# A change to a kernel

A Trainium2 kernel in raw Bass. Each change is traced through the code before it is run; then its result is given, and at the end why.

## The inputs

From the reference program:

~~~python
kernel_name = 'mk_hybrid_d2_jaxref_r8_174a96'
~~~

The reference program's inputs, by name, type and shape:

~~~text
L0_attn_a_x: float32 [2, 1024, 128]
L0_attn_a_Wq: float32 [1024, 128]
L0_attn_a_Wk: float32 [256, 128]
L0_attn_a_Wv: float32 [256, 128]
L0_attn_a_Wo: float32 [128, 1024]
L0_attn_a_qA: float32 [8, 128]
L0_attn_a_qB: float32 [1024, 8]
L0_attn_a_kA: float32 [8, 128]
L0_attn_a_kB: float32 [256, 8]
L0_attn_a_vA: float32 [8, 128]
L0_attn_a_vB: float32 [256, 8]
L0_attn_a_oA: float32 [8, 1024]
L0_attn_a_oB: float32 [128, 8]
L0_attn_b_Wq: float32 [128, 128]
L0_attn_b_bq: float32 [128]
L0_attn_b_Wk: float32 [128, 128]
L0_attn_b_bk: float32 [128]
L0_attn_b_Wv: float32 [128, 128]
L0_attn_b_bv: float32 [128]
L0_attn_b_Wo: float32 [128, 128]
L0_attn_b_bo: float32 [128]
L0_ffn_gate_query: float32 [16, 128]
L0_ffn_log_temp: float32 []
L0_ffn_w1: float32 [16, 128, 512]
L0_ffn_b1: float32 [16, 512]
L0_ffn_w2: float32 [16, 512, 128]
L0_ffn_b2: float32 [16, 128]
L1_attn_a_Wq: float32 [128, 128]
L1_attn_a_Wk: float32 [128, 128]
L1_attn_a_Wv: float32 [128, 128]
L1_attn_a_Wo: float32 [128, 128]
L1_attn_b_time_decay: float32 [128]
L1_attn_b_time_first: float32 [128]
L1_attn_b_time_mix_k: float32 [1, 1, 128]
L1_attn_b_time_mix_v: float32 [1, 1, 128]
L1_attn_b_time_mix_r: float32 [1, 1, 128]
L1_attn_b_W_key: float32 [128, 128]
L1_attn_b_W_value: float32 [128, 128]
L1_attn_b_W_receptance: float32 [128, 128]
L1_attn_b_W_output: float32 [128, 128]
L1_ffn_ln1_w: float32 [128]
L1_ffn_c_attn_w: float32 [128, 384]
L1_ffn_c_proj_w: float32 [128, 128]
L1_ffn_ln2_w: float32 [128]
L1_ffn_router_w: float32 [128, 8]
L1_ffn_w1: float32 [128, 2048]
L1_ffn_w2: float32 [2048, 128]
~~~

## The kernel

This version passes the check below. Parts that the changes do not touch are left out, as marked.

~~~python
from contextlib import ExitStack, contextmanager
import concourse.bass as bass
from concourse import mybir
import numpy as np
F32 = mybir.dt.float32
U32 = mybir.dt.uint32
BF16 = mybir.dt.bfloat16
F32R = mybir.dt.float32r
ALU = mybir.AluOpType
ACT = mybir.ActivationFunctionType
AX = mybir.AxisListType.X
P = 128
B, T = 2, 1024
NT = T // P
TT = B * NT
N = B * T
HALF = 512
MASKED = -1.0e30
NQ, NKV, HD, RANK = 16, 4, 64, 8
# ... lines 20 to 26 left out
EXP_AND_LN = 6
# ... lines 28 to 39 left out
def phase(S, n_sems):
    sems = S.pool[:n_sems]
    with S.nc.Block() as block:
        yield block, sems
    nums = [s.num for s in sems]
    S.nc.multi_engine_barrier(list(S.nc.engines), sems_to_clear=range(min(nums), max(nums) + 1))
class Chain:
    def __init__(self, eng, sem):
        self.eng, self.sem, self.n = eng, sem, 0
    def mark(self, ins):
        self.n += 1
        ins.then_inc(self.sem, 1)
        return self.n
    def wait(self):
        self.eng.wait_ge(self.sem, self.n)
    def link(self, ins):
        self.mark(ins)
        self.wait()
def layer_norm(S, src, loads=(), casts=()):
    with phase(S, 10) as (block, (dve_done, var_ready, std_ready, xn_ready, tp_ready, tp_read, src_landed, constants_landed, landed,
# ... lines 60 to 62 left out
            def _(sp):
                for n, (to, at) in enumerate(loads):
                    sp.dma_start(to, at).then_inc((src_landed, constants_landed, landed)[min(n, 2)], 16)
                sp.wait_ge(src_landed, 16)
                sp.wait_ge(constants_landed, 16)
                sp.wait_ge(landed, 16 * (len(loads) - 2))
        @block.vector
        def _(dve):
            ch = Chain(dve, dve_done)
            if loads:
                dve.wait_ge(src_landed, 16)
            for t in range(TT):
                ch.mark(dve.bn_stats(S.stats[:, t, :], src[:, t, :]))
            ch.wait()
            for t in range(TT):
                ch.mark(dve.bn_aggr(S.mv[:, t, :], S.stats[:, t, :]))
            ch.wait()
            dve.tensor_scalar(S.rstd[:, 0, :], S.mv[:, :, 1], 1e-5, None, ALU.add).then_inc(var_ready, 1)
            dve.wait_ge(std_ready, 1)
            ch.link(dve.reciprocal(S.rstd[:, 0, :], S.rstd[:, 0, :]))
            for t in range(TT):
                dve.tensor_scalar(S.XN[:, t, :], src[:, t, :], S.mv[:, t, 0:1], S.rstd[:, 0, t:t + 1],
                                  ALU.subtract, ALU.mult).then_inc(xn_ready, 1)
            if loads:
                dve.wait_ge(constants_landed, 16)
            for to, at in casts:
                dve.tensor_copy(to, at).then_inc(cast, 1)
        @block.tensor
        def _(pe):
            if loads:
                pe.wait_ge(constants_landed, 16)
            for g in range(TT // 4):
                pe.wait_ge(xn_ready, 4 * g + 4)
                if g >= 2:
                    pe.wait_ge(tp_read, g - 1)
                for k in range(4):
                    t = pe.transpose(S.PS[:, g % 2, k * P:(k + 1) * P], S.XN[:, 4 * g + k, :], S.ident[:])
                t.then_inc(tp_ready, 1)
        @block.scalar
        def _(act):
            act.wait_ge(var_ready, 1)
            act.activation(S.rstd[:, 0, :], S.rstd[:, 0, :], ACT.Sqrt).then_inc(std_ready, 1)
            for g in range(TT // 4):
                act.wait_ge(tp_ready, g + 1)
                act.activation(S.XTf[:, g * HALF:(g + 1) * HALF], S.PS[:, g % 2, :], ACT.Copy).then_inc(tp_read, 1)
class Unit:
    def __init__(self, chains, dst, bias=None, add_scale=None, rows=P, func=None, scale=None,
                 row_bias=None):
        self.chains, self.dst, self.bias, self.add_scale, self.rows = chains, dst, bias, add_scale, rows
        self.func, self.scale, self.row_bias = func, scale, row_bias
def products(S, units):
    on_dve = [u.add_scale is not None or u.row_bias is not None or (n % 2 == 0 and u.func is None) for n, u in enumerate(units)]
    before = [sum(on_dve[:n + 1]) for n in range(len(units))]
    def used(u):
        return max(sl.stop for sl, _ in u.chains)
    with phase(S, 3) as (block, (bank_ready, dve_read, act_read)):
        @block.tensor
        def _(pe):
            for n, u in enumerate(units):
                if n >= 4:
                    if on_dve[n - 4]:
                        pe.wait_ge(dve_read, before[n - 4])
                    else:
                        pe.wait_ge(act_read, n - 3 - before[n - 4])
                for sl, chain in u.chains:
                    for i, (lhsT, rhs) in enumerate(chain):
                        m = pe.matmul(S.PS[0:u.rows, n % 4, sl], lhsT, rhs, start=i == 0, stop=i == len(chain) - 1)
                m.then_inc(bank_ready, 1)
        @block.vector
        def _(dve):
            for n, u in enumerate(units):
                if not on_dve[n]:
                    continue
                dve.wait_ge(bank_ready, n + 1)
                bank = S.PS[0:u.rows, n % 4, 0:used(u)]
                if u.add_scale is not None:
                    dve.scalar_tensor_tensor(u.dst, bank, u.add_scale, u.dst, ALU.mult, ALU.add).then_inc(dve_read, 1)
                elif u.row_bias is not None:
                    dve.tensor_tensor(u.dst.rearrange("p (t c) -> p t c", c=P), bank.rearrange("p (t c) -> p t c", c=P),
                                      u.row_bias.unsqueeze(1).to_broadcast([P, HALF // P, P]), ALU.add).then_inc(dve_read, 1)
                elif u.scale is not None:
                    dve.tensor_scalar(u.dst, bank, u.scale, None, ALU.mult).then_inc(dve_read, 1)
                elif u.bias is not None:
                    dve.tensor_scalar(u.dst, bank, u.bias, None, ALU.add).then_inc(dve_read, 1)
                else:
                    dve.tensor_copy(u.dst, bank).then_inc(dve_read, 1)
        @block.scalar
        def _(act):
            for n, u in enumerate(units):
                if on_dve[n]:
                    continue
                act.wait_ge(bank_ready, n + 1)
                bank = S.PS[0:u.rows, n % 4, 0:used(u)]
                act.activation(u.dst, bank, u.func or (ACT.Identity if u.bias is not None else ACT.Copy),
                               bias=u.bias if u.bias is not None else 0.0,
                               scale=u.scale if u.scale is not None else 1.0).then_inc(act_read, 1)
def channel_units(S, w, dst, src=None, bias=None, func=None, scale=None):
    src = S.XTf if src is None else src
    return [Unit([(slice(0, HALF), [(w, src[:, n * HALF:(n + 1) * HALF])])], dst[:, n * HALF:(n + 1) * HALF],
                 bias=bias, func=func, scale=scale) for n in range(N // HALF)]
def token_units(S, w, dst, src=None, add_scale=None, bias=None):
# ... lines 164 to 170 left out
def passage(S, src, turn=None, pre=(), add=None, post=None, wcol=None, Y=None, to=None, loads=(), split=None):
    G, PS, eps = TT // 4, S.PS, 1e-5
# ... lines 173 to 179 left out
    before = [sum(on_dve[:n + 1]) for n in range(len(units))]
# ... lines 181 to 184 left out
    to = to or (lambda g: S.XTf[:, g * HALF:(g + 1) * HALF])
    def four(x, g):
# ... lines 187 to 191 left out
    with phase(S, 19) as (block, (in_turned, in_copied, pre_ready, pre_read, stats_done, var_ready, std_ready, rstd_ready, y_done,
# ... lines 193 to 196 left out
            def _(sp):
                for dst, at in loads:
                    sp.dma_start(dst, at).then_inc(landed, 16)
                for i in range(3 if split else 0):
                    for n, w in enumerate((T, keys)):
                        sp.wait_ge(part_done, max(part_no[g, n, i] for g in range(2) if (g, n) in widths))
                        for home in homes(S, 0, n, i, keys, True):
                            sp.dma_start(home.rearrange("d h t -> h d t"), parts[:, n, i, 0:w]).then_inc(stored, 16)
                if loads:
                    sp.wait_ge(landed, 16 * len(loads))
                if split:
                    sp.wait_ge(stored, 16 * 9)
        @block.tensor
        def _(pe):
# ... lines 211 to 216 left out
            def first(g):
# ... lines 218 to 259 left out
        def _(act):
# ... lines 261 to 266 left out
            for g in range(G + 3):
# ... lines 268 to 273 left out
                if 0 <= g - 2 < G:
                    act.wait_ge(tp_ready, g - 1)
                    act.activation(to(g - 2), PS[:, g % 2, :], ACT.Copy, scale=1.0 if wcol is None else wcol).then_inc(tp_read, 1)
                if units and 0 <= g - 3 < G:
                    for n in range(per * (g - 3), per * (g - 2)):
                        if not on_dve[n]:
                            u = units[n]
                            act.wait_ge(post_ready, n + 1)
                            act.activation(u.dst, PS[:, 4 + n % 4, :], ACT.Copy,
                                           scale=u.scale if u.scale is not None else 1.0).then_inc(act_read, 1)
                    for k, n, i in part_order if split else ():
                        if (k, i) in (((0, 0),), ((1, 0), (0, 1)), ((0, 2), (1, 1)), ((1, 2),))[g - 3]:
                            if i == 0:
                                u, m = units[per * k + n], per * k + n
                                act.wait_ge(post_ready, m + 1)
                                act.activation(part(k, n, 0), PS[:, 4 + m % 4, 0:widths[k, n]], ACT.Copy,
                                               scale=u.scale if u.scale is not None else 1.0).then_inc(part_done, 1)
# ... lines 291 to 297 left out
        def _(dve):
            ch = Chain(dve, stats_done)
            for g in range(G + 1):
                if g < G:
                    tiles = range(4 * g, 4 * g + 4)
                    if pre:
                        dve.wait_ge(pre_ready, g + 1)
                        dve.scalar_tensor_tensor(four(src, g), PS[:, 2 + g % 2, :], pre[g].add_scale, four(src, g), ALU.mult,
                                                 ALU.add).then_inc(pre_read, 1)
# ... lines 307 to 311 left out
                    ch.wait()
                    for t in tiles:
                        ch.mark(dve.bn_aggr(S.mv[:, t, :], S.stats[:, t, :]))
                    ch.wait()
                    v = S.mv[:, 4 * g:4 * g + 4, 1]
                    if Y is not None:
                        ch.mark(dve.tensor_scalar(S.rstd[:, 1, 4 * g:4 * g + 4], v, 1 + eps, eps * eps, ALU.mult, ALU.add))
                        ch.wait()
                    dve.tensor_scalar(S.rstd[:, 0, 4 * g:4 * g + 4], v, eps, None, ALU.add).then_inc(var_ready, 1)
                if g >= 1:
# ... lines 322 to 325 left out
                    for t in range(4 * g - 4, 4 * g):
                        dve.tensor_scalar(S.XN[:, t, :], src[:, t, :], S.mv[:, t, 0:1], S.rstd[:, 0 if Y is None else 1, t:t + 1],
                                          ALU.subtract, ALU.mult).then_inc(xn_ready, 1)
            for n, u in enumerate(units):
                if split and n % per == per - 1 and n // per >= 2:
                    for k in [x for x in rest_no if x[0] == n // per - 2]:
                        dve.wait_ge(part_done, part_no[k[0], k[1], 1])
                        dve.tensor_tensor(rest(*k), rest(*k), part(*k, 1), ALU.subtract).then_inc(rest_done, 1)
                if on_dve[n]:
                    dve.wait_ge(post_ready, n + 1)
                    bank = PS[:, 4 + n % 4, :]
                    if divmod(n, per) in widths:
                        dve.wait_ge(part_done, part_no[n // per, n % per, 0])
                        dve.scalar_tensor_tensor(rest(*divmod(n, per)), bank[:, 0:widths[divmod(n, per)]],
                                                 u.scale if u.scale is not None else 1.0, part(*divmod(n, per), 0), ALU.mult,
                                                 ALU.subtract).then_inc(dve_read, 1)
                    elif u.row_bias is not None:
                        dve.tensor_tensor(u.dst.rearrange("p (t c) -> p t c", c=P), bank.rearrange("p (t c) -> p t c", c=P),
                                          u.row_bias.unsqueeze(1).to_broadcast([P, HALF // P, P]), ALU.add).then_inc(dve_read, 1)
# ... lines 345 to 347 left out
        def _(pool):
            for g in range(G if Y is not None else 0):
                pool.wait_ge(rstd_ready, g + 1)
                for t in range(4 * g, 4 * g + 4):
                    pool.tensor_scalar(Y[:, t, :], src[:, t, :], S.mv[:, t, 0:1], S.rstd[:, 0, t:t + 1],
                                       ALU.subtract, ALU.mult).then_inc(y_done, 1)
# ... lines 354 to 374 left out
def side_jobs(ng, nu, nk, use_max, lead):
# ... lines 376 to 379 left out
    if use_max:
        first, second = row_jobs(nk)
# ... lines 382 to 411 left out
def four_heads(S, Q, K, V, AO, nk, tri, use_max, SLOTS):
    units, PS, nu, ng = units_of(nk), S.PS, len(units_of(nk)), B * NH // 4
# ... lines 414 to 419 left out
    first, second = row_jobs(nk)
# ... lines 421 to 435 left out
        side, kt, _ = unit
# ... lines 437 to 446 left out
    with phase(S, 26) as (block, sems):
        (cols_ready, exp_done, masked, pv_done, evicted, job_ready, job_read, split_done, c_split, c_copied,
         summed, part_done, rest_done, zeroed, v_ready, ones_set, stored) = sems[:17]
# ... lines 450 to 459 left out
        def _(sp):
# ... lines 461 to 495 left out
            if use_max:
                for i in range(2):
                    sp.dma_start(S.Kst[64 * i + products_of:64 * i + rows_of_stack, :, :].rearrange("p s (n c) -> p (s n) c", c=P),
                                 S.ones_b[0:3, :].unsqueeze(1).to_broadcast([3, 2 * SLOTS * keys // P, P])).then_inc(ones_set, 16)
# ... lines 500 to 518 left out
        def _(pe):
# ... lines 520 to 543 left out
            def values(U):
# ... lines 545 to 548 left out
                if u == 0 and h0 == 0:
                    pe.wait_ge(v_ready, b + 1)
# ... lines 551 to 662 left out
        def _(act):
# ... lines 664 to 668 left out
            for s in range(1, total + LAG + 2):
# ... lines 670 to 672 left out
                for half in range(1 if U < total and narrow(U) else 2):
                    if U < total:
# ... lines 675 to 680 left out
                        if narrow(U):
                            act.activation(S.Pt[:, U % PBUFS, :, c0:HALF].rearrange("p (h a) c -> p a h c", a=2),
                                           PS[:, bank:bank + 2, 0:2 * (HALF - c0)].rearrange("p a (h c) -> p a h c", h=2),
                                           ACT.Exp).then_inc(exp_done, 1)
                            continue
                        act.activation(S.Pt[:, U % PBUFS, 2 * half:2 * half + 2, c0:HALF], PS[:, bank:bank + 2, c0:HALF], ACT.Exp).then_inc(exp_done, 1)
# ... lines 687 to 689 left out
        def _(pool):
# ... lines 691 to 693 left out
            for b in range(B):
                pool.tensor_copy(S.Vx[:, NT * b:NT * (b + 1), :, 0:HD8], V[:, b].rearrange("p t (h e) -> p t h e", e=HD8)).then_inc(v_ready, 1)
            for U in range(total):
                if use_max and U in second_batch:
                    i = second_batch[U]
                    for n in range(2 if i < 2 else 0):
                        pool.wait_ge(part_done, 2 * i + n + 1)
                        x = chunks[n]
                        pool.tensor_tensor(x, x, S.parts[:, n, i, 0:part_width[n]], ALU.subtract).then_inc(rest_done, 1)
# ... lines 703 to 709 left out
        def _(dve):
            own = Chain(dve, split_done)
# ... lines 712 to 726 left out
            for s, events in enumerate(steps):
# ... lines 728 to 730 left out
                if not use_max and s - 1 in second_batch:
                    i = second_batch[s - 1]
                    for n in range(2):
# ... lines 734 to 737 left out
                        if i < 2:
                            dve.wait_ge(part_done, 2 * i + n + 1)
                            dve.tensor_tensor(chunks[n], chunks[n], part, ALU.subtract).then_inc(rest_done, 1)
                for e in events:
# ... lines 742 to 772 left out
                    else:
# ... lines 774 to 777 left out
                        inv = S.rinv[:, out % 2]
                        dve.reciprocal(inv, bank[:, :, :, HD8]).then_inc(summed, 1)
                        dve.wait_ge(summed, out + 1)
                        t0 = NT * b + 4 * side
# ... lines 782 to 786 left out
        outer, S.ctx = S.ctx, ctx
        SLOTS = 4 if len(units_of(nk)) < 4 else 3
        S.Qst, S.Kst = S.sb("q_stack", [P, 2 * SLOTS, T], BF16), S.sb("k_stack", [P, 2 * SLOTS, P * nk(NT - 1)], BF16)
        S.Vx, S.parts = S.sb("v_ones", [P, TT, NH, 32]), S.sb("parts", [P, 2, 3, T], BF16)
        S.Pt, S.Oc, S.rinv = S.sb("probs", [P, PBUFS, 4, HALF]), S.sb("o_sum", [P, 2, HALF]), S.sb("sum_inv", [P, 2, 4, 4])
        S.nmax, S.cs, S.ct = S.sb("neg_max4", [P, 2, 4, 12]), S.sb("c_split4", [P, 2, 96], BF16), S.sb("c_turned4", [P, 2, P], BF16)
        AO = K.rearrange("p (t c) -> p t c", c=P)
        four_heads(S, Q, K, V.rearrange("p (b t c) -> p b t c", b=B, c=P), AO, nk, tri, use_max, SLOTS)
        S.ctx = outer
# ... lines 796 to 819 left out
def wide_heads(S, D, R):
    PS, total, x = S.PS, WINDOWS * STEPS, split_b(S.XTf)
# ... lines 822 to 858 left out
    with phase(S, 18) as (block, (rows_ready, max_done, exp_done, inv_done, pool_normed, act_normed, turned, act_copied,
# ... lines 860 to 864 left out
        def _(sp):
            for g in range(1, NKV):
                last = max(number[job] for job in order if job[0] in ("rope", "value") and job[1] == 2 * g - 1)
                sp.wait_ge(job_ready, last + 1)
                sp.dma_start(R.W[:], D["l0a_w"][g]).then_inc(w_loaded, 16)
                sp.dma_start(R.lb[:], D["l0a_lb"][g]).then_inc(w_loaded, 16)
                sp.wait_ge(job_ready, number["out", 2 * g - 1, 1] + 1)
                sp.dma_start(R.wo[:], D["l0a_wo"][g]).then_inc(o_loaded, 16)
                sp.dma_start(R.oa[:], D["l0a_oa"][g]).then_inc(o_loaded, 16)
# ... lines 874 to 952 left out
        def _(act):
# ... lines 954 to 958 left out
            for s in range(-1, total + NT + LATE + 2):
# ... lines 960 to 976 left out
                if 0 <= r < total and on_act(r):
                    act.wait_ge(inv_done, r + 1)
                    act.activation(R.Pr[:, r % RING, :], R.Pr[:, r % RING, :], ACT.Copy,
                                   scale=R.rinv4[:, r % 4:r % 4 + 1]).then_inc(act_normed, 1)
# ... lines 981 to 983 left out
        def _(dve):
            def turn_part(job, blocks):
                u = unit_no[job[1:]]
                for i in blocks:
                    src, to = slice(32 * i, 32 * i + 32), slice(32 * (i ^ 1), 32 * (i ^ 1) + 32)
                    ins = dve.scalar_tensor_tensor(R.t_sin[to, u % 3, :], PS[src, bank_of(job), :], scale_of(job),
                                                   R.sinT[src, job[2] % 2 * HALF:(job[2] % 2 + 1) * HALF], ALU.mult, ALU.mult)
                return ins
            def read(job):
                bank = bank_of(job)
                dve.wait_ge(job_ready, number[job] + 1)
                if job[0] == "lora":
# ... lines 996 to 999 left out
                    ins = dve.scalar_tensor_tensor(dst, PS[:, bank, 0:(448, 256)[part]], LORA_SCALE, dst, ALU.mult, ALU.add)
# ... lines 1001 to 1010 left out
                else:
                    _, w, part = job
                    t0 = NT * (w % B) + 4 * part
                    dst = S.X[:, t0:t0 + 4, :].rearrange("p t c -> p (t c)")
                    ins = dve.scalar_tensor_tensor(dst, PS[:, bank, :], 1.0, dst, ALU.mult, ALU.add)
# ... lines 1016 to 1043 left out
        def _(pool):
# ... lines 1045 to 1048 left out
            def low(u):
                pool.wait_ge(hi_done, u + 1)
                for rows, hi, lo in targets(u):
                    for own in (sums, rows_divided, lows):
                        if own.n:
                            own.wait()
# ... lines 1055 to 1080 left out
def attention_l0a(S, D, loads, casts):
    with ExitStack() as ctx:
        outer, S.ctx = S.ctx, ctx
        R = Wide(S)
        layer_norm(S, S.X, casts=casts, loads=loads[:2] + [
            (R.W[:], D["l0a_w"][0]), (R.lb[:], D["l0a_lb"][0]), (R.la[:], D["l0a_la"]), (R.cosT[:], D["rope_cos"]),
            (R.sinT[:], D["rope_sin"]), (R.wo[:], D["l0a_wo"][0]), (R.oa[:], D["l0a_oa"][0]), (R.ob[:], D["l0a_ob"])] + loads[2:])
        wide_heads(S, D, R)
        S.ctx = outer
def moe_l0(S, D, post, keys=None):
    with ExitStack() as ctx:
        outer, S.ctx = S.ctx, ctx
        tA, dA = S.sb("snk_t", [P, NT, B * E0]), S.sb("snk_d", [P, NT, B * E0])
        R = B * E0
# ... lines 1095 to 1115 left out
        PS = S.PS
        with phase(S, 13) as (block, (lg, dve_done, to_act, from_act, tp, bc, spread, landed, i_ready, i_copied, marked,
# ... lines 1118 to 1122 left out
            def _(sp):
                for q in range(4):
                    es = slice(4 * q, 4 * q + 4)
                    sp.dma_start(W1a[:, es, :] if q < 3 else W1b[:], D["l0f_w1"][q].rearrange("e p f -> p e f")).then_inc(landed, 16)
                    sp.dma_start(W2[:, es, :, :].rearrange("p e f c -> p (e f) c"),
                                 D["l0f_w2"][q].rearrange("e (f p) c -> p (e f) c", p=P)).then_inc(landed, 16)
                    for e in range(4 * q, 4 * q + 4):
                        sp.dma_start(b1[B * CAP * (e % 2):B * CAP * (e % 2 + 1), e // 2, :],
                                     D["l0f_b1"][e:e + 1, :].to_broadcast([B * CAP, DFF0])).then_inc(landed, 16)
                    for i in range(4):
                        sp.dma_start(b2[CAP * i:CAP * (i + 1), q, :],
                                     D["l0f_b2"][q, i:i + 1, :].to_broadcast([CAP, P])).then_inc(landed, 16)
                sp.wait_ge(landed, 16 * 10 * 4)
            @block.tensor
            def _(pe):
# ... lines 1138 to 1142 left out
                for it in range(SINK - 1):
# ... lines 1144 to 1146 left out
                    pe.matmul(psv, maxB[:].to_broadcast([R, P]), S.ident[0:R, 0:R], start=True, stop=True).then_inc(tp, 1)
# ... lines 1148 to 1168 left out
            def _(act):
                a = Chain(act, from_act)
                act.add_instruction(mybir.InstLoadActFuncSet(name=S.nc.get_next_instruction_name(), act_func_set_id=EXP_AND_LN,
                                                             engine=mybir.EngineType.Activation))
# ... lines 1173 to 1204 left out
            def _(dve):
# ... lines 1206 to 1218 left out
                for it in range(SINK):
                    ch.link(dve.tensor_reduce(mA[:], t3, AX, ALU.max))
                    dve.tensor_tensor(d3, t3, wide(mA), ALU.subtract).then_inc(to_act, 1)
# ... lines 1222 to 1233 left out
                    if it < SINK - 1:
# ... lines 1235 to 1237 left out
                        dve.tensor_tensor(dA[:], tA[:], tall(colmax[:]), ALU.subtract).then_inc(to_act, 1)
# ... lines 1239 to 1244 left out
                        dve.tensor_tensor(colw[:], colmax[:], psv, ALU.subtract).then_inc(to_act, 1)
                        k += 1
                        ch.wait()
# ... lines 1248 to 1253 left out
                    else:
                        dve.tensor_tensor(t3, t3, wide(mA), ALU.subtract).then_inc(bc, 1)
                        dve.wait_ge(tp, 3 * it + 1)
                for r in range(CAP // 8):
# ... lines 1258 to 1267 left out
                    if r < CAP // 8 - 1:
                        ch.link(ins)
                        ch.link(dve.match_replace(aB, v8, left, -3.0e38))
# ... lines 1271 to 1273 left out
                def spread_out(i, v, b):
                    es = slice(E0 * b, E0 * (b + 1))
                    dve.tensor_tensor(dg[:, i, es, :], v[:].unsqueeze(1).to_broadcast([R, E0, CAP]),
                                      S.ident[0:R, es].unsqueeze(2).to_broadcast([R, E0, CAP]), ALU.mult).then_inc(spread, 1)
# ... lines 1278 to 1289 left out
                for i, col in enumerate((idxc, gc)):
                    for s in range(NS):
# ... lines 1292 to 1294 left out
                        ch.link(dve.tensor_tensor_reduce(diag[:, i, :], row, S.ident[:], 1.0, 0.0, ALU.mult, ALU.add, col[:, s:s + 1]))
        PAIRS = E0 // 2
        with phase(S, 6) as (block, (up_ready, up_read, turned, gelu_done, eo_ready, eo_read)):
# ... lines 1298 to 1338 left out
            def _(act):
                for p in range(PAIRS):
                    act.wait_ge(turned, p + 1)
                    if p >= 4:
                        act.wait_ge(eo_ready, (p - 4) // 2 + 1)
                    act.activation(H[:, p % 4, :, :].rearrange("p f s -> p (f s)"), PS[:, 2 + p % 2, :],
                                   ACT.Gelu_apprx_tanh).then_inc(gelu_done, 1)
            @block.gpsimd
            def _(pool):
                for s in range(NS - POOL_SLOTS, NS):
                    pool.tensor_scalar(OHT[:, s, :], S.iota[:], idxc[:, s:s + 1], gc[:, s:s + 1],
                                       ALU.is_equal, ALU.mult)
            @block.vector
            def _(dve):
                def add_bias(q):
                    dve.wait_ge(eo_ready, q + 1)
                    dve.tensor_tensor(EO[:, :, q, :], PS[:, 4 + q % 2, 0:B * P].rearrange("p (b c) -> p b c", b=B),
                                      b2[:, q, :].unsqueeze(1).to_broadcast([P, B, P]), ALU.add).then_inc(eo_read, 1)
                for p in range(PAIRS):
                    dve.wait_ge(up_ready, p + 1)
                    if p >= 2:
                        dve.wait_ge(turned, p - 1)
                    dve.tensor_tensor(Hs[:, p % 2, :], PS[:, p % 2, :], b1[:, p, :], ALU.add).then_inc(up_read, 1)
                    if p < NS - POOL_SLOTS:
                        dve.tensor_scalar(OHT[:, p, :], S.iota[:], idxc[:, p:p + 1], gc[:, p:p + 1],
                                          ALU.is_equal, ALU.mult)
                    if p >= 4 and p % 2 == 0:
                        add_bias(p // 2 - 2)
                for q in range(PAIRS // 2 - 2, PAIRS // 2):
                    add_bias(q)
        units = []
        for b in range(B):
            for t4 in range(NT // 4):
# ... lines 1372 to 1374 left out
                t0 = b * NT + 4 * t4
                units.append(Unit(chains, S.X[:, t0:t0 + 4, :].rearrange("p t c -> p (t c)"), add_scale=1.0))
        parts = W2.rearrange("p e f c -> p (e f c)").bitcast(BF16)[:, 0:2 * 3 * T].rearrange("p (n i t) -> p n i t", n=2, i=3)
        passage(S, S.X, pre=units, post=post, split=keys and (parts, keys))
        S.ctx = outer
def attention_l0b(S, D):
    with ExitStack() as ctx:
        outer, S.ctx = S.ctx, ctx
        Q, K, V = S.qkv
        w, bias = S.w["L0_attn_b"], S.b_rows
        QKt = S.QKV[:, 0:2 * N].rearrange("p (i t c) -> p i t c", i=2, c=P)
        moe_l0(S, D, by_group(token_units(S, w["q"], QKt[:, 0], bias=bias[:, 0, :]), token_units(S, w["k"], QKt[:, 1], bias=bias[:, 1, :]),
                              token_units(S, w["v"], V.rearrange("p (t c) -> p t c", c=P), bias=bias[:, 2, :])))
        with ExitStack() as S.ctx:
            sq = S.sb("l0b_sq", [P, 4, NT, P])
            norm, half_bo = S.sb("l0b_norm", [P, 4, NT, NH]), S.sb("l0b_half_bo", [P, P])
            parts = S.sb("l0b_parts", [P, 2, 3, T], BF16)
            chunks = [(QKt[:, i, NT * b:NT * (b + 1), :], (Q, K)[i][:, b * T:(b + 1) * T]) for b in range(B) for i in range(2)]
            part_order = [(0, 0), (1, 0), (0, 1), (0, 2), (1, 1), (1, 2)]
            part_no = {x: k + 1 for k, x in enumerate(part_order)}
            with phase(S, 13) as (block, (squared, summed, rooted, inverse, done, divided, turned, copied, halved, part_done,
                                          q_rest, k_rest, stored)):
                @block.sync
                def _(sp):
                    for n, i in part_order:
                        sp.wait_ge(part_done, part_no[n, i])
                        for home in homes(S, 0, n, i, T, False):
                            sp.dma_start(home.rearrange("d h t -> h d t"), parts[:, n, i, :]).then_inc(stored, 16)
                    sp.wait_ge(stored, 16 * 11)
                @block.scalar
                def _(act):
                    for c, (x, out) in enumerate(chunks):
                        act.activation(sq[:, c], x, ACT.Square).then_inc(squared, 1)
                    for c in range(4):
                        act.wait_ge(summed, c + 1)
                        act.activation(norm[:, c], norm[:, c], ACT.Sqrt).then_inc(rooted, 1)
                    for c, (x, out) in enumerate(chunks):
                        act.wait_ge(turned, c + 1)
                        banks = S.PS[:, 2 * (c % 2):2 * (c % 2) + 2, :].rearrange("p a c -> p (a c)")
                        act.activation(out, banks, ACT.Copy).then_inc(copied, 1)
                        for n, i in (((0, 0),), ((1, 0), (0, 1)), ((0, 2), (1, 1)), ((1, 2),))[c]:
                            if i == 0:
                                act.wait_ge(copied, n + 1)
                            else:
                                act.wait_ge((q_rest, k_rest)[n], i)
                            act.activation(parts[:, n, i, :], chunks[n][1], ACT.Copy).then_inc(part_done, 1)
                @block.vector
                def _(dve):
                    ch = Chain(dve, done)
                    def total(c):
                        dve.wait_ge(squared, c + 1)
                        dve.tensor_reduce(norm[:, c], sq[:, c].rearrange("p t (h e) -> p t h e", e=HD8), AX,
                                          ALU.add).then_inc(summed, 1)
                    total(0)
                    for c, (x, out) in enumerate(chunks):
# ... lines 1430 to 1435 left out
                        dve.scalar_tensor_tensor(heads, heads, L0B_SCALE if c % 2 == 0 else 1.0,
                                                 norm[:, c].unsqueeze(3).to_broadcast([P, NT, NH, HD8]), ALU.mult,
                                                 ALU.mult).then_inc(divided, 1)
                    for i in range(2):
                        dve.wait_ge(part_done, part_no[1, i])
                        keys = chunks[1][1]
                        dve.tensor_tensor(keys, keys, parts[:, 1, i, :], ALU.subtract).then_inc(k_rest, 1)
                @block.tensor
                def _(pe):
                    for c, (x, out) in enumerate(chunks):
                        pe.wait_ge(divided, c + 1)
                        if c >= 2:
                            pe.wait_ge(copied, c - 1)
                        for t in range(NT):
                            m = pe.transpose(S.PS[:, 2 * (c % 2) + t // 4, t % 4 * P:(t % 4 + 1) * P], x[:, t, :], S.ident[:])
                        m.then_inc(turned, 1)
                @block.gpsimd
                def _(pool):
                    pool.tensor_scalar(half_bo[:], bias[:, 3, :], 0.5, None, ALU.mult).then_inc(halved, 1)
                    pool.wait_ge(halved, 1)
                    pool.tensor_tensor(S.X[:], S.X[:], half_bo[:].unsqueeze(1).to_broadcast([P, TT, P]), ALU.add)
                    for i in range(2):
                        pool.wait_ge(part_done, part_no[0, i])
                        queries = chunks[0][1]
                        pool.tensor_tensor(queries, queries, parts[:, 0, i, :], ALU.subtract).then_inc(q_rest, 1)
        S.ctx = ctx
        turn = narrow_attention(S, Q, K, V, lambda j: j + 1, "diag", False)
        passage(S, S.X, turn=turn, pre=token_units(S, w["o"], S.X, src=turn[1], add_scale=0.5))
        S.ctx = outer
def channel_qkv(S, q, k, v):
    Q, K, V = S.qkv
    return by_group(channel_units(S, q, Q, scale=HD8 ** -0.5), channel_units(S, k, K),
# ... lines 1468 to 1473 left out
def enter_l1(S, turn, pre):
    w = S.w["c_attn"]
    with ExitStack() as ctx:
        outer, S.ctx = S.ctx, ctx
        parts = S.sb("first_parts", [P, 2, 3, T], BF16)
        passage(S, S.X, turn=turn, pre=pre, Y=S.Y, wcol=S.ln1[:], post=channel_qkv(S, *(w[:, i * P:(i + 1) * P] for i in range(3))),
                split=(parts, T))
        S.ctx = outer
def block_l1(S, D):
    with ExitStack() as ctx:
        outer, S.ctx = S.ctx, ctx
# ... lines 1485 to 1489 left out
        passage(S, S.Y, turn=turn, pre=token_units(S, S.w["c_proj"], S.Y, src=turn[1], add_scale=1.0), wcol=S.ln2[:], loads=loads)
        moe_l1(S, W1, W2, S.Y)
        S.ctx = outer
def moe_l1(S, W1, W2, Y):
# ... lines 1494 to 1496 left out
    gate, g2 = S.sb("rt_g", [P, TT, E1]), S.sb("rt_g2", [P, TT, E1])
    H, PAIRS = S.sb("l1f_h", [P, 2, 4, N]), E1 // 2
    PS = S.PS
    psr = PS[:, 7, 0:TT * E1].rearrange("p (t e) -> p t e", e=E1)
    with phase(S, 8) as (block, (routed, shifted, exped, done, h_ready, gelu_done, y_ready, y_read)):
# ... lines 1502 to 1533 left out
        def _(act):
            for p in range(PAIRS):
                for u in range(16):
                    f, n = divmod(u, 4)
                    if p == 1 and u == 4:
                        act.wait_ge(shifted, 1)
                        act.activation(ex[:], lo[:], ACT.Exp).then_inc(exped, 1)
                    act.wait_ge(h_ready, 16 * p + u + 1)
                    if p >= 2 and u == 0:
                        act.wait_ge(y_ready, 8 * (p - 1))
                    act.activation(H[:, p % 2, f, n * HALF:(n + 1) * HALF], PS[:, u % 4, :], ACT.Gelu).then_inc(gelu_done, 1)
        @block.vector
        def _(dve):
            ch = Chain(dve, done)
            def wide(x):
                return x.to_broadcast([P, TT, E1])
            dve.wait_ge(routed, 1)
            ch.link(dve.tensor_reduce(mx[:], psr, AX, ALU.max))
            dve.tensor_tensor(lo[:], psr, wide(mx[:].unsqueeze(2)), ALU.subtract).then_inc(shifted, 1)
            dve.wait_ge(exped, 1)
            ch.link(dve.tensor_reduce(sm[:], ex[:], AX, ALU.add))
            ch.link(dve.reciprocal(sm[:], sm[:]))
            ch.link(dve.tensor_tensor(ex[:], ex[:], wide(sm[:].unsqueeze(2)), ALU.mult))
            for t in range(TT):
                ch.mark(dve.max(t8[:, t, :], ex[:, t, :]))
            ch.wait()
            for t in range(TT):
                ch.mark(dve.max_index(i8[:, t, :], t8[:, t, :], ex[:, t, :]))
            ch.wait()
            ch.link(dve.tensor_copy(if8[:], i8[:]))
            ch.link(dve.tensor_tensor(sm[:].unsqueeze(2), t8[:, :, 0:1], t8[:, :, 1:2], ALU.add))
            ch.link(dve.reciprocal(sm[:], sm[:]))
            ch.link(dve.tensor_tensor(t8[:, :, 0:2], t8[:, :, 0:2], sm[:].unsqueeze(2).to_broadcast([P, TT, 2]), ALU.mult))
            iota8 = S.iota[:, 0:E1].unsqueeze(1).to_broadcast([P, TT, E1])
            for i, g in enumerate((gate, g2)):
                ch.link(dve.tensor_tensor(g[:], wide(if8[:, :, i:i + 1]), iota8, ALU.is_equal))
                ch.link(dve.tensor_tensor(g[:], g[:], wide(t8[:, :, i:i + 1]), ALU.mult))
            ch.link(dve.tensor_tensor(gate[:], gate[:], g2[:], ALU.add))
            for u in range(8 * PAIRS):
                p, e, g = u // 8, u % 8 // 4, u % 4
                dve.wait_ge(y_ready, u + 1)
                if u >= 4:
                    dve.wait_ge(y_read, 4 * (u - 3))
                for k in range(4):
                    t = 4 * g + k
                    dve.scalar_tensor_tensor(Y[:, t, :], PS[:, 4 + u % 4, k * P:(k + 1) * P], gate[:, t, 2 * p + e:2 * p + e + 1],
                                             Y[:, t, :], ALU.mult, ALU.add).then_inc(y_read, 1)
def rwkv(S, D):
    with ExitStack() as ctx:
        outer, S.ctx = S.ctx, ctx
        T1 = T + 1
        Xs = S.sb("rw_x", [P, B, T1])
        O, Pn, Qn = (S.sb(f"rw_{x}", [P, B, T1]) for x in ("o", "pn", "qn"))
        Z, A, Bc, A2, B2 = (S.sb(f"rw_{x}", [P, B, T]) for x in ("z", "a", "bc", "a2", "b2"))
        num, den, inv, gate, out = (S.sb(f"rw_{x}", [P, B, T]) for x in ("num", "den", "inv", "gate", "out"))
        scaled, rest = S.sb("rw_scaled", [P, 3, 2, P]), S.sb("rw_rest", [P, 3])
        decay, neg_decay, neg_first = (S.sb(f"rw_{x}", [P, 1]) for x in ("decay", "neg_decay", "neg_first"))
        weights = [S.w["rwkv"][x] for x in "kvr"]
        passage(S, S.X, add=S.Y, to=lambda g: Xs[:, g // 2, 1 + g % 2 * HALF:1 + (g % 2 + 1) * HALF])
# ... lines 1593 to 1604 stand in the diff
                                          start=j == 0, stop=j == 1)
                    return m
# ... lines 1607 to 1613 stand in the diff
                for b in range(B):
                    pe.wait_ge(z_ready, b + 1)
                    project(2, 0, b).then_inc(r_ready, 1)
            @block.vector
            def _(dve):
                ch = Chain(dve, dve_done)
                ch.link(dve.tensor_scalar(rest[:], S.tmix[:], -1.0, 1.0, ALU.mult, ALU.add))
                for j, share in enumerate((S.tmix, rest)):
                    dve.tensor_scalar(scaled[:, 0, j, :], weights[0], share[:, 0:1], None, ALU.mult).then_inc(k_scaled, 1)
                dve.memset(O[:, :, 0:1], -1e38)
                dve.memset(Pn[:, :, 0:1], 0.0)
                dve.memset(Qn[:, :, 0:1], 0.0)
                dve.memset(Xs[:, :, 0:1], 0.0).then_inc(primed, 1)
# ... lines 1627 to 1658 stand in the diff
                act.wait_ge(dve_done, 1)
                for i in (1, 2):
                    for j, share in enumerate((S.tmix, rest)):
                        act.activation(scaled[:, i, j, :], weights[i], ACT.Copy, scale=share[:, i:i + 1]).then_inc(vr_scaled, 1)
                a.wait()
                act.wait_ge(decayed, 1)
# ... lines 1665 to 1677 stand in the diff
                        for c in range(B):
                            act.wait_ge(r_ready, c + 1)
                            act.activation(gate[:, c], banks(0, c), ACT.Sigmoid).then_inc(gated, 1)
        enter_l1(S, None, token_units(S, S.w["rwkv"]["o"], S.X, src=out.rearrange("p b t -> p (b t)"), add_scale=1.0))
        S.ctx = outer
SQUARES = ["l0b_q", "l0b_k", "l0b_v", "l0b_o", "l1a_q", "l1a_k", "l1a_v", "l1a_o", "c_proj",
           "rw_k", "rw_v", "rw_r", "rw_o"]
PACKED = [(n, P) for n in SQUARES + ["ident", "group", "ones"]] + [
    ("before", 2 * P), ("behind", 2 * P), ("c_attn", 3 * P), ("router", E1), ("gq", E0), ("ln1", 1), ("ln2", 1), ("tmix", 3),
    ("tdecay", 1), ("tfirst", 1), ("iota", T), ("tokid", NT)]
def program(nc, D, out):
    with ExitStack() as ctx:
        S = Stage(nc, ctx)
        S.X, S.XN = S.sb("x_res", [P, TT, P]), S.sb("x_norm", [P, TT, P])
        S.XTf = S.sb("x_norm_t", [P, N])
        S.stats, S.mv, S.rstd = S.sb("ln_stats", [P, TT, 6]), S.sb("ln_mv", [P, TT, 2]), S.sb("ln_rstd", [P, 2, TT])
        S.PS = ctx.enter_context(nc.psum_tensor("psum_banks", [P, 8, HALF], F32))
        packed, c0, at = S.sb("packed", [P, sum(w for _, w in PACKED)]), 0, {}
        for name, w in PACKED:
            at[name], c0 = packed[:, c0:c0 + w], c0 + w
        S.ident, S.group, S.ones, S.iota, S.tokid = (at[x] for x in ("ident", "group", "ones", "iota", "tokid"))
        S.ln1, S.ln2, S.tmix, S.tdecay, S.tfirst = (at[x] for x in ("ln1", "ln2", "tmix", "tdecay", "tfirst"))
        S.gq = at["gq"]
        S.ident_b, S.ones_b = (S.sb(x, [P, P], BF16) for x in ("ident_b", "ones_b"))
        S.before, S.behind = (S.sb(x, [P, 2, P], BF16) for x in ("before", "behind"))
        S.w = {"L0_attn_b": {x: at[f"l0b_{x}"] for x in "qkvo"}, "L1_attn_a": {x: at[f"l1a_{x}"] for x in "qkvo"},
               "c_attn": at["c_attn"], "c_proj": at["c_proj"], "router": at["router"],
               "rwkv": {x: at[f"rw_{x}"] for x in "kvro"}}
        S.b_rows = S.sb("b_rows", [P, 4, P])
        S.ltemp = S.sb("ltemp", [P, 1])
        S.q_parts = nc.dram_tensor("q_parts", (B, 3, HD8, NH, T), BF16).ap()
        S.k_eight = nc.dram_tensor("k_eight", (B, 8, HD8, NH, T), BF16).ap()
        by_token = "(t p) c -> p t c"
        attention_l0a(S, D, [(S.X[:], D["x"].rearrange(by_token, p=P)), (packed[:], D["packed"]),
                             (S.b_rows[:], D["b_rows"].to_broadcast([P, 4, P])), (S.ltemp[:], D["ltemp"].to_broadcast([P, 1]))],
                      [(S.ident_b[:], S.ident[:]), (S.ones_b[:], S.ones[:]),
                       (S.before.rearrange("p r q -> p (r q)"), at["before"]), (S.behind.rearrange("p r q -> p (r q)"), at["behind"])])
        S.QKV, S.Y = S.sb("qkv", [P, 3 * N]), S.sb("l1f_y", [P, TT, P])
        S.qkv = [S.QKV[:, i * N:(i + 1) * N] for i in range(3)]
# ... lines 1717 to 1722 left out
        with phase(S, 2) as (block, (added, stored)):
            @block.vector
            def _(dve):
                for g in range(4):
                    four = slice(4 * g, 4 * g + 4)
                    dve.tensor_tensor(S.X[:, four, :], S.X[:, four, :], S.Y[:, four, :], ALU.add).then_inc(added, 1)
            @block.sync
            def _(sp):
                for g in range(4):
                    four = slice(4 * g, 4 * g + 4)
                    sp.wait_ge(added, g + 1)
                    sp.dma_start(out.rearrange(by_token, p=P)[:, four, :], S.X[:, four, :]).then_inc(stored, 16)
                sp.wait_ge(stored, 16 * 4)
def layouts(i):
# ... lines 1737 to 1739 left out
    half = np.concatenate([np.arange(0, HD, 2), np.arange(1, HD, 2)])
    cols = []
    for g in range(NKV):
        q = [(g * REP + h) * HD + half for h in range(REP)]
        cols.append((np.concatenate(q), np.concatenate([g * HD + half] * 2), g * HD + np.arange(HD)))
# ... lines 1745 to 1773 left out
    D["iota"] = np.tile(np.arange(T, dtype=f), (P, 1))
    D["tokid"] = (np.arange(P)[:, None] + P * np.arange(NT)[None, :]).astype(f)
    inv = (f(1) / np.power(f(10000.0), np.arange(0, HD, 2, dtype=f) / f(HD))).astype(f)
    ang = np.arange(T, dtype=f)[:, None] * inv[None, :]
# ... lines 1778 to 1781 left out
def kernel(**inputs):
# ... lines 1783 to 1791 left out
    return r.results[0]["out_x"].reshape(B, T, P)
~~~

## The check

Each version is built for the chip and then run in the instruction-level simulator with its race detector on. The run must end, and the outputs must be finite and agree with the reference within bounds. A version can fail by a data race, a semaphore race, a deadlock, NaN or inf, wrong values, a read of memory that it has not written, or a refusal by the build. The simulator fills memory that was never written with NaN and refuses most reads of bytes that still belong to an earlier tile.

## Change 1, to the kernel above

~~~diff
--- before.py
+++ after.py
@@ -1593,12 +1593,14 @@
         prev, cur = slice(0, T), slice(1, T1)
         def banks(first, b):
             return S.PS[:, first + 2 * b:first + 2 * b + 2, :].rearrange("p a c -> p (a c)")
-        with phase(S, 14) as (block, (dve_done, act_done, primed, decayed, k_scaled, vr_scaled, k_ready, v_ready, r_ready, z_ready,
-                                      exp_out, den_ready, inverse, gated)):
+        with phase(S, 19) as (block, (dve_done, act_done, pool_done, primed, decayed, k_scaled, vr_scaled, k_ready, v_ready, r_ready,
+                                      z_ready, exp_out, sums_ready, values_ready, first_den_ready, second_den_ready,
+                                      inverse, gated, weighted)):
+            den_ready = (first_den_ready, second_den_ready)
             @block.tensor
             def _(pe):
-                def project(i, first, b):
-                    for n in range(T // HALF):
+                def project(i, first, b, half=None):
+                    for n in range(T // HALF) if half is None else (half,):
                         for j in range(2):
                             t0 = n * HALF + 1 - j
                             m = pe.matmul(S.PS[:, first + 2 * b + n, :], scaled[:, i, j, :], Xs[:, b, t0:t0 + HALF],
@@ -1607,7 +1609,8 @@
                 pe.wait_ge(primed, 1)
                 pe.wait_ge(k_scaled, 2)
                 for b in range(B):
-                    project(0, 0, b).then_inc(k_ready, 1)
+                    for n in range(T // HALF):
+                        project(0, 0, b, n).then_inc(k_ready, 1)
                 pe.wait_ge(vr_scaled, 4)
                 for b in range(B):
                     project(1, 4, b).then_inc(v_ready, 1)
@@ -1627,32 +1630,56 @@
                 dve.wait_ge(primed, 1)
                 dve.wait_ge(decayed, 1)
                 for b in range(B):
-                    dve.wait_ge(k_ready, b + 1)
-                    ch.link(dve.tensor_tensor_scan(O[:, b, cur], decay[:].to_broadcast([P, T]), banks(0, b), -1e38, ALU.add, ALU.max))
+                    for n in range(T // HALF):
+                        dve.wait_ge(k_ready, 2 * b + n + 1)
+                        t0 = n * HALF
+                        ch.link(dve.tensor_tensor_scan(O[:, b, 1 + t0:1 + t0 + HALF], decay[:].to_broadcast([P, HALF]),
+                                                       S.PS[:, 2 * b + n, :], O[:, b, t0:t0 + 1], ALU.add, ALU.max))
                     dve.tensor_tensor(Z[:, b], banks(0, b), O[:, b, prev], ALU.subtract).then_inc(z_ready, 1)
                 for b in range(B):
                     dve.wait_ge(exp_out, 4 * b + 2)
-                    ch.mark(dve.tensor_tensor_scan(Qn[:, b, cur], A2[:, b], B2[:, b], 0.0, ALU.mult, ALU.add))
+                    dve.tensor_tensor_scan(Qn[:, b, cur], A2[:, b], B2[:, b], 0.0, ALU.mult, ALU.add).then_inc(sums_ready, 1)
+                    dve.wait_ge(sums_ready, b + 1)
                     dve.wait_ge(v_ready, b + 1)
-                    ch.link(dve.tensor_tensor(B2[:, b], B2[:, b], banks(4, b), ALU.mult))
+                    ch.mark(dve.tensor_tensor(B2[:, b], B2[:, b], banks(4, b), ALU.mult))
                     dve.wait_ge(exp_out, 4 * b + 4)
-                    ch.link(dve.tensor_tensor(den[:, b], Qn[:, b, prev], A[:, b], ALU.mult))
-                    dve.tensor_tensor(den[:, b], den[:, b], Bc[:, b], ALU.add).then_inc(den_ready, 1)
-                    ch.mark(dve.tensor_tensor(Z[:, b], Bc[:, b], banks(4, b), ALU.mult))
-                    ch.link(dve.tensor_tensor_scan(Pn[:, b, cur], A2[:, b], B2[:, b], 0.0, ALU.mult, ALU.add))
-                    ch.link(dve.tensor_tensor(num[:, b], Pn[:, b, prev], A[:, b], ALU.mult))
-                    ch.mark(dve.tensor_tensor(num[:, b], num[:, b], Z[:, b], ALU.add))
+                    dve.tensor_tensor(Z[:, b], Bc[:, b], banks(4, b), ALU.mult).then_inc(values_ready, 1)
+                    ch.wait()
+                    dve.tensor_tensor_scan(Pn[:, b, cur], A2[:, b], B2[:, b], 0.0, ALU.mult, ALU.add).then_inc(values_ready, 1)
+                    if b > 0:
+                        ch.link(dve.tensor_tensor(den[:, b], Qn[:, b, prev], A[:, b], ALU.mult))
+                        dve.tensor_tensor(den[:, b], den[:, b], Bc[:, b], ALU.add).then_inc(second_den_ready, 1)
+                dve.wait_ge(values_ready, 2 * B)
                 for b in range(B):
+                    dve.wait_ge(den_ready[b], 1)
                     dve.wait_ge(inverse, b + 1)
-                    dve.wait_ge(den_ready, b + 1)
                     ch.link(dve.tensor_tensor(B2[:, b], den[:, b], inv[:, b], ALU.mult))
-                    ch.link(dve.scalar_tensor_tensor(inv[:, b], B2[:, b], 2.0, inv[:, b], ALU.subtract, ALU.mult))
-                    ch.link(dve.scalar_tensor_tensor(num[:, b], num[:, b], -1.0, inv[:, b], ALU.mult, ALU.mult))
-                    dve.wait_ge(gated, b + 1)
-                    dve.tensor_tensor(out[:, b], num[:, b], gate[:, b], ALU.mult)
+                    ch.mark(dve.scalar_tensor_tensor(inv[:, b], B2[:, b], 2.0, inv[:, b], ALU.subtract, ALU.mult))
+                ch.wait()
+                for b in range(B):
+                    dve.wait_ge(weighted, b + 1)
+                    dve.scalar_tensor_tensor(out[:, b], num[:, b], -1.0, inv[:, b], ALU.mult, ALU.mult)
+            @block.gpsimd
+            def _(pool):
+                own = Chain(pool, pool_done)
+                pool.wait_ge(sums_ready, 1)
+                pool.wait_ge(exp_out, 4)
+                own.link(pool.tensor_tensor(den[:, 0], Qn[:, 0, prev], A[:, 0], ALU.mult))
+                pool.tensor_tensor(den[:, 0], den[:, 0], Bc[:, 0], ALU.add).then_inc(first_den_ready, 1)
+                for b in range(B):
+                    pool.wait_ge(values_ready, 2 * b + 2)
+                    pool.wait_ge(exp_out, 4 * b + 4)
+                    own.link(pool.tensor_tensor(num[:, b], Pn[:, b, prev], A[:, b], ALU.mult))
+                    own.mark(pool.tensor_tensor(num[:, b], num[:, b], Z[:, b], ALU.add))
+                own.wait()
+                for b in range(B):
+                    pool.wait_ge(gated, b + 1)
+                    pool.tensor_tensor(num[:, b], num[:, b], gate[:, b], ALU.mult).then_inc(weighted, 1)
             @block.scalar
             def _(act):
                 a = Chain(act, act_done)
+                act.add_instruction(mybir.InstLoadActFuncSet(name=S.nc.get_next_instruction_name(), act_func_set_id=EXP_AND_LN,
+                                                             engine=mybir.EngineType.Activation))
                 a.link(act.activation(neg_decay[:], S.tdecay[:], ACT.Exp))
                 act.activation(decay[:], neg_decay[:], ACT.Copy, scale=-1.0).then_inc(decayed, 1)
                 a.mark(act.activation(neg_first[:], S.tfirst[:], ACT.Copy, scale=-1.0))
@@ -1665,13 +1692,14 @@
                 for b in range(B):
                     act.wait_ge(z_ready, b + 1)
                     four = (A2, 1.0, neg_decay[:]), (B2, -1.0, decay[:]), (A, 1.0, S.tfirst[:]), (Bc, -1.0, neg_first[:])
-                    for x, sign, bias in four:
-                        a.mark(act.activation(x[:, b], Z[:, b], ACT.Relu, bias=bias, scale=sign))
-                    a.wait()
-                    for x, _, _ in four:
-                        act.activation(x[:, b], x[:, b], ACT.Exp, scale=-1.0).then_inc(exp_out, 1)
+                    for two in (four[0:2], four[2:4]):
+                        for x, sign, bias in two:
+                            a.mark(act.activation(x[:, b], Z[:, b], ACT.Relu, bias=bias, scale=sign))
+                        a.wait()
+                        for x, _, _ in two:
+                            act.activation(x[:, b], x[:, b], ACT.Exp, scale=-1.0).then_inc(exp_out, 1)
                 for b in range(B):
-                    act.wait_ge(den_ready, b + 1)
+                    act.wait_ge(den_ready[b], 1)
                     a.link(act.activation(inv[:, b], den[:, b], ACT.Ln))
                     act.activation(inv[:, b], inv[:, b], ACT.Exp, scale=-1.0).then_inc(inverse, 1)
                     if b == 0:
~~~

### Trace

1. The hunks in order, all in `rwkv`.
- Hunk 1: `phase(S, 14)` becomes `phase(S, 19)`. New names are `pool_done`, `sums_ready`, `values_ready`, `first_den_ready`, `second_den_ready`, `weighted`; `den_ready` becomes a tuple. `project` gains `half`.
- Hunk 2: the k projection increments `k_ready` per bank (banks 0..3).
- Hunk 3, DVE: the `O` scan is split in halves with a pointer initial. `Qn`, `B2`, `Z`, `Pn` and `den[:, 1]` are resequenced, and the tail on `inv` and `out` is rewritten.
- Hunk 3, Pool: a new block handles `den[:, 0]`, `num` and the gate product.
- Hunk 3, ACT: an activation table load is added at the start.
- Hunk 4: Relu and Exp go in pairs, and ACT waits on `den_ready[b]`.

2. Semaphore count. The first printed row of names holds 10 (`dve_done` to `r_ready`), the second 6 (`z_ready` to `second_den_ready`), the third 3. That is 19, equal to the request. `passage` takes 19 and `four_heads` 26 from the same pool, so the pool is long enough.

3. Projection. `for n in range(T // HALF) if half is None else (half,)` parses as a conditional iterable. `project(0, 0, b, n)` writes bank 2b+n with two matmuls, j=0 with start and j=1 with stop, and returns the second. `k_ready` counts 1, 2, 3, 4 for banks 0, 1, 2, 3. DVE waits `2 * b + n + 1`: 1, 2, 3, 4. Does DVE read a bank PE is still writing? While DVE reads bank 0, PE is on bank 1 or later, or on v banks 4..7. The r projection returns to banks 0 and 1 only after `pe.wait_ge(z_ready, b + 1)`, and `z_ready` is attached to the last reader of those banks for that b. For b=1 it goes to banks 2 and 3 after `z_ready` 2. No bank meets two engines at once.

4. Split scan. For n=0 the initial is `O[:, b, 0:1]`, set by `dve.memset(O[:, :, 0:1], -1e38)`. That memset precedes the one carrying `primed`, and `dve.wait_ge(primed, 1)` stands before the loop; the Trainium skill gives VectorE as strict FIFO. The output covers columns 1..512. For n=1 the initial is column 512, the last column of the first half, and output is 513..1024. Could column 512 be read stale? A per-partition operand read right after its writer is exactly the hazard the skill warns about, but `ch.link` puts a semaphore wait between the scans. The recurrence max(decay + O, k) is unchanged, since -1e38 is also the old immediate.

5. Scan operands. The broadcast decay is SBUF, the k bank is the only PSUM tensor input, and the initial is an fp32 [P, 1] SBUF column. The skill's Vector page names `tensor_tensor_scan` with a pointer scalar, and both SBUF operands start at partition 0. The form is legal there. `Z` for b then reads all of banks 2b, 2b+1 and columns 0..1023 of `O`, after both links.

6. ACT pairs. For b=0: Relu of A2 and B2, `a.wait()`, two Exp (`exp_out` 1, 2); Relu of A and Bc, wait, two Exp (3, 4). For b=1 the counts are 5..8. DVE's `4 * b + 2` still means A2 and B2 are finished and `4 * b + 4` still means all four. Could DVE overwrite `Z` while the second pair of Relus reads it? `dve.tensor_tensor(Z[:, b], Bc[:, b], ...)` follows `dve.wait_ge(exp_out, 4 * b + 4)`, which comes after those Relus. No.

7. DVE middle part. At b=0 the `Qn` scan increments `sums_ready` to 1 and DVE waits for 1 before overwriting `B2`. `B2` is marked, the `Z` product gives `values_ready` 1, and `ch.wait()` covers `B2` before the `Pn` scan reads it. `Pn` gives 2. At b=1 the values are `sums_ready` 2, `values_ready` 3 and 4. The new `den[:, 1]` reads `Qn[:, 1, prev]`, guarded by the `sums_ready` wait of 2, and its product is linked before the add. All increments of each of these semaphores come from one engine in order, so no threshold can be met by the wrong one.

8. Pool's first sum. `pool.wait_ge(sums_ready, 1)` orders `Qn[:, 0, 1:]`. Who writes column 0? A DVE memset without its own increment; a later DVE memset raises `primed`, DVE waits for it, then issues the scan. Hence `sums_ready` follows it. The `exp_out` wait of 4 orders A and Bc. The product is linked before the in-place add. The operands are all SBUF, so the ban on PSUM for GpSimd is kept.

9. Pool `num`. b=0 waits `values_ready` 2, b=1 waits 4: both `Z` and `Pn` of that b have ended. `Pn` column 0 is covered as in step 8. The product is linked, the add marked, and `own.wait()` covers both adds before the gate products. Does DVE write `Z` or `Pn` later? `Z[:, b]` and `Pn[:, b]` are each touched once after the Z subtraction, so no write meets Pool's reads.

10. Denominators. `den[:, 0]` is Pool's with `first_den_ready`, `den[:, 1]` is DVE's with `second_den_ready`. If one semaphore had served both, ACT's wait for 1 could be met by either; the split removes that. ACT waits the matching one before `Ln`, and DVE waits `den_ready[b]` before its own read, which covers the Pool-written half.

11. Tail. `dve.wait_ge(values_ready, 2 * B)` waits for 4, so both `Pn` scans have read `B2` before it is reused. After `inverse` b+1 the `B2` product is linked and the correction of `inv` marked; `ch.wait()` precedes its use. `weighted` b+1 covers `num`. The value is (num·gate)·(-1)·((den·inv - 2)·inv), the same product as before in another order.

12. Could engines block? ACT's first `Ln` needs Pool's first sum, which needs only the first `Qn` scan and four Exps. The sigmoids need r, which needs the two `Z` subtractions, already issued before DVE's second loop. ACT's second `Ln` needs DVE's `den[:, 1]`, which waits on `exp_out` 8 and v, both earlier. Pool needs `gated`, which follows the first inverse and r. DVE's tail needs `weighted`, which nothing in DVE's tail feeds. No cycle.

13. The added table load has the form `moe_l0` uses with the same id. It is the first ACT instruction in the block, and Exp and Ln use it. Sigmoid and the return to `Ln` need later loads, as before the change; the skill says a compiler pass puts a load before every activation that needs one.

14. Weighing. No fault was found. The riskiest new access is Pool's read of `Pn` and the rewritten `Z`, closed by `pool.wait_ge(values_ready, 2 * b + 2)`. The residual doubt is the builder's handling of the scan's pointer initial and of the table load. The forecast is a pass.

Verdict before the run: it passes the check (chance of passing: 90 in 100).

### Result

The version passed the check. It also gave the right result on a Trainium2 chip.

## Why change 1 passed

A near version failed with a semaphore race:

~~~text
SemaphoreRace: DVE (I-22958) increments semaphore 114:stage_sem14 from 1 to 2 and is not ordered after Activation (I-23034)'s wait for it >= 1, which can be met by Pool (I-22981) (incremented it to 1) and also by this update: on hardware the wait may pass after either.
~~~

From that version to this one:

~~~diff
--- before.py
+++ after.py
@@ -1594,6 +1594,8 @@
         def banks(first, b):
             return S.PS[:, first + 2 * b:first + 2 * b + 2, :].rearrange("p a c -> p (a c)")
-        with phase(S, 18) as (block, (dve_done, act_done, pool_done, primed, decayed, k_scaled, vr_scaled, k_ready, v_ready, r_ready,
-                                      z_ready, exp_out, sums_ready, values_ready, den_ready, inverse, gated, weighted)):
+        with phase(S, 19) as (block, (dve_done, act_done, pool_done, primed, decayed, k_scaled, vr_scaled, k_ready, v_ready, r_ready,
+                                      z_ready, exp_out, sums_ready, values_ready, first_den_ready, second_den_ready,
+                                      inverse, gated, weighted)):
+            den_ready = (first_den_ready, second_den_ready)
             @block.tensor
             def _(pe):
@@ -1647,8 +1649,8 @@
                     if b > 0:
                         ch.link(dve.tensor_tensor(den[:, b], Qn[:, b, prev], A[:, b], ALU.mult))
-                        dve.tensor_tensor(den[:, b], den[:, b], Bc[:, b], ALU.add).then_inc(den_ready, 1)
+                        dve.tensor_tensor(den[:, b], den[:, b], Bc[:, b], ALU.add).then_inc(second_den_ready, 1)
                 dve.wait_ge(values_ready, 2 * B)
                 for b in range(B):
-                    dve.wait_ge(den_ready, b + 1)
+                    dve.wait_ge(den_ready[b], 1)
                     dve.wait_ge(inverse, b + 1)
                     ch.link(dve.tensor_tensor(B2[:, b], den[:, b], inv[:, b], ALU.mult))
@@ -1664,5 +1666,5 @@
                 pool.wait_ge(exp_out, 4)
                 own.link(pool.tensor_tensor(den[:, 0], Qn[:, 0, prev], A[:, 0], ALU.mult))
-                pool.tensor_tensor(den[:, 0], den[:, 0], Bc[:, 0], ALU.add).then_inc(den_ready, 1)
+                pool.tensor_tensor(den[:, 0], den[:, 0], Bc[:, 0], ALU.add).then_inc(first_den_ready, 1)
                 for b in range(B):
                     pool.wait_ge(values_ready, 2 * b + 2)
@@ -1698,5 +1700,5 @@
                             act.activation(x[:, b], x[:, b], ACT.Exp, scale=-1.0).then_inc(exp_out, 1)
                 for b in range(B):
-                    act.wait_ge(den_ready, b + 1)
+                    act.wait_ge(den_ready[b], 1)
                     a.link(act.activation(inv[:, b], den[:, b], ACT.Ln))
                     act.activation(inv[:, b], inv[:, b], ACT.Exp, scale=-1.0).then_inc(inverse, 1)
~~~

The version holds because each batch's denominator has its own semaphore. After the change two engines finish denominators: Pool does `den[:, 0]`, DVE does `den[:, 1]`, and nothing orders one after the other.

In the near version both ended in `.then_inc(den_ready, 1)` and ACT waited with `act.wait_ge(den_ready, b + 1)`. The message shows the result: Pool's I-22981 brought the semaphore to 1, DVE's I-22958 brought it from 1 to 2, and ACT's wait for >= 1 could be met by either. If DVE came first, ACT would take `Ln` of `den[:, 0]` before Pool had finished it; that order is not shown by the run. The rule behind the message: an increment that could also meet a `>=` wait, in place of the increments that the wait counted, must be ordered after that wait or after the increments that the wait counted; DVE's was ordered after neither.

Here Pool's add carries `first_den_ready`, DVE's carries `second_den_ready`, and `den_ready = (first_den_ready, second_den_ready)` lets ACT and DVE use `wait_ge(den_ready[b], 1)`. Each semaphore has a single increment, so a wait for 1 names its producer. In the kernel before the change one `den_ready` was safe because DVE alone incremented it, in batch order.

The trace in hindsight. The forecast was right. Step 10 decided it: it names the ambiguity of a shared semaphore and the split that removes it. Step 2 leans partly on left-out lines, for the size of the semaphore pool, inferred from `phase` requests of 19 and 26; step 13 leaves the placing of later table loads to the compiler pass, which the kernel's code does not show. The result settles the doubts left open in step 14, the scan's pointer initial and the added table load, for the simulator and, by the reported chip run, for the values there.

To carry over, when a change moves one of several increments of a semaphore to another engine, check whether any wait for a lower count could now be met by the other engine's increment; if nothing orders them, order them or give each producer its own semaphore.
